# A change to a kernel

A Trainium2 kernel in raw Bass for eight cores. Each change is traced through the code before it is run; then its result is given, and at the end why.

## The inputs

The reference program's inputs, by name, type and shape, before any split over the cores:

~~~text
x: float32 [2, 512, 1024]
ctx_4096: float32 [2, 1024, 1024]
L0_attn_Wq: float32 [1024, 1024]
L0_attn_Wk: float32 [1024, 1024]
L0_attn_Wv: float32 [1024, 1024]
L0_attn_Wo: float32 [1024, 1024]
L0_xattn_x1_scale: float32 [1]
L0_xattn_x1_zp: float32 [1]
L0_xattn_x2_scale: float32 [1]
L0_xattn_x2_zp: float32 [1]
L0_ffn_gate_w: float32 [2752, 1024]
L0_ffn_up_w: float32 [2752, 1024]
L0_ffn_down_w: float32 [1024, 2752]
L0_ffn_gate_a: float32 [16, 1024]
L0_ffn_gate_b: float32 [2752, 16]
L0_ffn_up_a: float32 [16, 1024]
L0_ffn_up_b: float32 [2752, 16]
L0_ffn_down_a: float32 [16, 2752]
L0_ffn_down_b: float32 [1024, 16]
~~~

## The kernel

This version passes the check below. Parts that the changes do not touch are left out, as marked.

~~~python
import numpy as np
import concourse.bass as bass
from concourse import mybir
F32 = mybir.dt.float32
F32R = mybir.dt.float32r
BF16 = mybir.dt.bfloat16
FP16 = mybir.dt.float16
ALU = mybir.AluOpType
ACT = mybir.ActivationFunctionType
AX = mybir.AxisListType
NCORES = 8
P = 128
BATCH, SEQ, D = 2, 512, 1024
NK = D // P
KC = SEQ // P
NH, HD = 32, 32
HG = P // HD
NG = NH // HG
HALF = 512
# ... lines 20 to 26 left out
P_SCALE = 8192.0
ROUND = float(1.5 * 2 ** 23)
QMID, QMAX = 128.0, 255.0
KCH = 4
# ... lines 31 to 33 left out
DCOL = ((0, 346, 346), (346, 348, 348), (694, 346, 330))
LAST_BANKS = (2, 0, 1)
LAST_TILES = -(-LASTW // P)
SLOT = 2 * DW
# ... lines 38 to 40 left out
NATT = O0 + 4
def _ffn_chunks():
    order, gate, up, down = [], {}, {}, {}
    n = NATT
# ... lines 45 to 61 left out
NCH = NATT + len(FFN)
# ... lines 63 to 65 left out
LOW = ["G" if c < 2 or O0 <= c < NATT else "V" for c in range(NCH)]
RAW_CYCLE = ["e4", "b1", "e0", "e1", "e2", "e3", "b2", "b3", "e5", "e6", "e7", "b4", "b0"]
def raw_slot(c):
    return f"b{c % BASE_RAW}" if c < NATT else RAW_CYCLE[(c - NATT) % len(RAW_CYCLE)]
# ... lines 70 to 74 left out
QUARTERS = 4
SCORE_LAG, TURN_LAG, AV_LAG = 7, 9, 10
SUM_LAG, NORM_LAG = 13, 14
HIGH_SLOT = {O0 - 2: (4, 5, 6, 7), O0 - 1: (8, 9, 10, 11), O0: (16, 17, 18, 19), O0 + 1: (20, 21, 22, 23), O0 + 2: (24, 25, 26, 27),
             O0 + 3: (28, 29, 30, 31), O0 + 4: (32, 32, 33, 33), O0 + 5: (36, 36, 37, 37), O0 + 6: (39, 39, 40, 40)}
LOW_SLOT = {9: (4, 4, 4, 4), 10: (8, 10, 12, 14), 11: (16, 18, 20, 22), NATT: (34, 35, 36, 37),
            NATT + 1: (38, 39, 40, 40), NATT + 2: (42, 43)}
OUT_SLOT = [[32, 33, 34, 35, 37, 39, 42], [35, 36, 37, 38, 39, 40, 41]]
RESIDUAL_SLOT = [36, 38]
# ... lines 84 to 90 stand in the diff
def scored(i):
    first = i - SCORE_LAG
    return (first, first + 1) if first % 2 == 0 and 0 <= first < NH else ()
def loaded_count(c):
    users = RAW_USERS[raw_slot(c)]
    return sum(32 if K0 <= n < O0 else 16 for n in users[:users.index(c) + 1])
UNITS = [(0, 0), (0, 1), (1, 0), (1, 1), (0, 2), (0, 3), (1, 2), (1, 3)]
UNITS += [(c, t) for c in range(2, NCH) if not K0 <= c < O0 for t in range(KC if c in (4, 5) else 1)]
def used_count(c, t=None):
# ... lines 100 to 102 left out
def wait(eng, sem, count):
    if count > 0:
        eng.wait_ge(sem, count)
class Memory:
    def __init__(self, nc, start):
        self.nc, self.top = nc, start
    def new(self, name, shape, dt):
        size = int(np.prod(shape[1:])) * (2 if dt in (BF16, FP16) else 4)
        at = self.top
        self.top += -(-size // 32) * 32
        return self.nc.alloc_sbuf_tensor_at(name, shape, dt, offset=at), at
    def over(self, at, name, shape, dt):
        return self.nc.alloc_sbuf_tensor_at(name, shape, dt, offset=at)
def build_program(nc):
    x_in = nc.dram_tensor("x", (KC, P, D), F32, kind="ExternalInput").ap()
    ctx_in = nc.dram_tensor("ctx", (NK, P, D), F32, kind="ExternalInput").ap()
    tab_in = nc.dram_tensor("tab", (P, P + 2 * HD + 2 * KC * HD), F32, kind="ExternalInput").ap()
    quant_in = nc.dram_tensor("quant", (4,), F32, kind="ExternalInput").ap()
    watt = nc.dram_tensor("watt", (NATT, P, KCH, HALF), F32, kind="ExternalInput").ap()
# ... lines 122 to 124 left out
    gu_a = nc.dram_tensor("gu_a", (P, NK, R3), F32, kind="ExternalInput").ap()
# ... lines 126 to 129 left out
    xT_hi, at_region = mem.new("xT_hi", [P, NK, SEQ], F32R)
    xT_lo, _ = mem.new("xT_lo", [P, NK, SEQ], F32R)
# ... lines 132 to 140 left out
    assert at_region + 4 * SLOT * 3 <= at_region + 8 * NK * SEQ <= at_region + 4 * SLOT * 4
# ... lines 142 to 144 left out
    for i in range(BASE_RAW):
        one, at = mem.new(f"base_raw{i}", [P, SLOT], F32)
        base_raw.append(one)
        base_lo.append(mem.over(at, f"base_lo{i}", [P, SLOT], F32R))
    w_hi, _ = mem.new("w_hi", [P, NW, SLOT], F32R)
    q2, at_q2 = mem.new("q2", [P, NK, D], BF16)
# ... lines 151 to 166 left out
    a_raw = mem.over(at_pT, "a_raw", [P, NK, R3], F32)
    a_hi = mem.over(at_pT + 4 * NK * R3, "a_hi", [P, NK, R3], F32R)
    a_lo = mem.over(at_pT + 8 * NK * R3, "a_lo", [P, NK, R3], F32R)
# ... lines 170 to 173 left out
    xres, _ = mem.new("xres", [P, D], F32)
    attn, at_attn = mem.new("attn", [P, D], F32)
    xn = mem.over(at_attn, "xn", [P, D], F32)
    angles = mem.over(at_attn, "angles", [P, 2, KC, HG, HD], F32)
    sil = mem.over(at_attn, "sil", [P, HALF], F32)
    hid = mem.over(at_attn + 4 * HALF, "hid", [P, HALF], F32)
# ... lines 180 to 186 left out
    code = mem.over(at_rope_k, "code", [P, D], BF16)
    q1T = mem.over(at_rope_k + 2 * D, "q1T", [P, NK, P], BF16)
    tab, _ = mem.new("tab_sb", [P, P + 2 * HD + 2 * KC * HD], F32)
    ident_b, _ = mem.new("ident_b", [P, P], BF16)
    ones, _ = mem.new("ones", [P, P], BF16)
# ... lines 192 to 195 left out
    mv, _ = mem.new("mv", [P, KC + 2, 2], F32)
    var, _ = mem.new("var", [P, KC + 2], F32)
    dev, _ = mem.new("dev", [P, KC + 2], F32)
    rstd, _ = mem.new("rstd", [P, KC + 2], F32)
# ... lines 200 to 203 left out
    warm, _ = mem.new("warm", [P, 2], F32)
# ... lines 205 to 211 left out
    S1, Z1, S2, Z2, R1, R2, D1, D2, S12, S12D1, KDD, CSC, CBI = (scal[:, i:i + 1] for i in range(13))
    bank = [nc.alloc_psum_tensor(f"bank{i}", [P, HALF], F32) for i in range(8)]
# ... lines 214 to 223 left out
    def width(c):
        if c < NATT:
            return KCH * HALF
        kind, b, _ = FFN[c - NATT]
        return {"g": KCH * HALF, "u": KCH * HALF, "gu": KCH * 2 * LASTW}.get(kind, 2 * DW)
    def chunk_source(c):
        if c < NATT:
            return watt[c]
        kind, b, i = FFN[c - NATT]
# ... lines 233 to 235 left out
    sem = nc.alloc_semaphore
    x_loaded = [[sem(f"x_loaded{t}_{h}") for h in range(2)] for t in range(KC)]
    tab_loaded, quant_loaded = sem("tab_loaded"), sem("quant_loaded")
    c_loaded = [sem(f"c_loaded{i}") for i in range(NCR)]
    raw_loaded = {s: sem(f"raw_loaded_{s}") for s in RAW_USERS}
    a_loaded, db_loaded = sem("a_loaded"), sem("db_loaded")
    gb_loaded = [sem(f"gb_loaded{i}") for i in range(2)]
    stored = sem("stored")
    first_hi_made, w_hi_made, used = sem("first_hi_made"), sem("w_hi_made"), sem("used")
    low_made = {"V": sem("low_made_vector"), "G": sem("low_made_pool")}
    dve_seq, const_made, eps_made, scal_made = (sem(n) for n in ("dve_seq", "const_made", "eps_made", "scal_made"))
    ln_var, ln_dev, ln_rstd = sem("ln_var"), sem("ln_dev"), sem("ln_rstd")
    ln_x = [sem("ln_x_by_vector"), sem("ln_x_by_scalar")]
    x_turned, x_hi_made, x_lo_made = sem("x_turned"), sem("x_hi_made"), sem("x_lo_made")
    rope_ab, rope_c = sem("rope_ab"), sem("rope_c")
    angles_made, angles_turned, rope_k_made, keys_made, k_swapped, k_sin, k_cos, k_sum, k_hi, k_lo = (sem(n) for n in (
        "angles_made", "angles_turned", "rope_k_made", "keys_made", "k_swapped", "k_sin", "k_cos", "k_sum", "k_hi", "k_lo"))
    rope_turned, rope_hi, rope_lo = sem("rope_turned"), sem("rope_hi"), sem("rope_lo")
    v1_made, v_rest, v2_made, v3_made = (sem(n) for n in ("v1_made", "v_rest", "v2_made", "v3_made"))
    c_scaled, c_rounded, c_coded = sem("c_scaled"), sem("c_rounded"), sem("c_coded")
    score_done, max_made, exp_done = sem("score_done"), sem("max_made"), sem("exp_done")
    p_turned, p_hi_made, p_lo_made, av_done = (sem(n) for n in ("p_turned", "p_hi_made", "p_lo_made", "av_done"))
    rinv_made, o_summed, o_normed = sem("rinv_made"), sem("o_summed"), sem("o_normed")
# ... lines 259 to 266 stand in the diff
    sil_made, hid_made = sem("sil_made"), sem("hid_made")
    h_turned, h_hi_made, h_lo_made = sem("h_turned"), sem("h_hi_made"), sem("h_lo_made")
    t2_made, t2_turned, t2_hi, t2_lo, lora_done, t2_done = (sem(n) for n in ("t2_made", "t2_turned", "t2_hi", "t2_lo", "lora_done", "t2_done"))
    y_added, y_done = sem("y_added"), sem("y_done")
    X_BANK = [(6, 7), (4, 5)]
    Q_BANK = [4, 7]
    S_BANK = [4, 5]
    O_BANK = 7
    Y_BANK = [0, 1]
    P_BANK = [6, 2]
    A_BANK = 3
    C_BANK = [2, 3]
# ... lines 279 to 283 left out
    def gate_bank(b):
        return 2 * (b % 2)
    def up_bank(b):
        return 2 * (b % 2) + (b < NB - 1)
# ... lines 288 to 290 left out
    with block:
        @block.sync
        def _(sp):
            def load_chunk(c):
# ... lines 295 to 309 left out
                src = chunk_source(c)
                if K0 <= c < O0:
                    pair = c - K0
                    at = slice(2 * P * (pair % 2), 2 * P * (pair % 2 + 1))
                    for i in range(2):
                        sp.dma_start(raw(c)[:, 8 * P * i:8 * P * (i + 1)].rearrange("p (k c) -> p k c", k=KCH),
                                     watt[K0 + 2 * (pair // 2) + i][:, :, at]).then_inc(raw_loaded[s], 16)
                elif src is not None:
                    sp.dma_start(raw(c)[:, 0:width(c)], src.rearrange("p k c -> p (k c)")).then_inc(raw_loaded[s], 16)
                else:
                    _, b, i = FFN[c - NATT]
# ... lines 321 to 323 left out
            def load_context(i):
                wait(sp, c_coded, i - NCR + 1)
# ... lines 326 to 333 left out
            for t in range(KC):
                for h in range(2):
                    cols = slice(h * HALF, (h + 1) * HALF)
                    sp.dma_start((xtile[t] if t else xres)[:, cols], x_in[t][:, cols]).then_inc(x_loaded[t][h], 16)
# ... lines 338 to 357 left out
            for c in range(NATT, NCH):
                if c == after_attention:
                    sp.wait_ge(av_done, NH)
                    sp.dma_start(a_raw[:, :, :], gu_a).then_inc(a_loaded, 16)
                if c == NATT + len(RAW_CYCLE):
                    sp.wait_ge(prod_done, 2)
# ... lines 364 to 368 left out
            for i, j in enumerate(LAST_BANKS):
                at, _, n = DCOL[j]
                sp.wait_ge(y_done, i + 1)
                sp.dma_start(out[:, at:at + n], xres[:, at:at + n]).then_inc(stored, 16)
            sp.wait_ge(stored, 16 * len(DCOL))
        @block.tensor
        def _(pe):
# ... lines 376 to 392 left out
            def project(c, t, parts=(0, 1, 2)):
                kind, h, i = PROJ[c]
                dst = bank[Q_BANK[h] if kind == "q" else t][:, :]
# ... lines 396 to 399 left out
            def turn_x(t):
                for h in range(2):
                    pe.wait_ge(ln_x[t % 2], 2 * (t // 2) + h + 1)
                    wait(pe, x_lo_made, 2 * (t - 2) + h + 1 if t >= 2 else 0)
# ... lines 404 to 440 left out
            def score(pair):
# ... lines 442 to 444 left out
                wait(pe, exp_done, pair[0])
                pe.wait_ge(k_lo, g + 1)
                for n, (q, k) in enumerate(((qT_hi, kT_hi), (qT_hi, kT_lo), (qT_lo, kT_hi))):
                    for i in pair:
                        rows = slice(HD * (i % HG), HD * (i % HG + 1))
# ... lines 450 to 453 left out
            def turn_prob(i):
                pe.wait_ge(exp_done, i + 1)
                wait(pe, p_lo_made, i - 1)
# ... lines 457 to 462 left out
            def attend(i):
# ... lines 464 to 468 left out
                if i % HG == 0:
                    wait(pe, o_summed, i // HG)
                dst = bank[O_BANK][:, 3 * HD * (i % HG):3 * HD * (i % HG + 1)]
                for c in range(KC):
                    high = (pT_hi, 3 * HD)
                    low = (pT_lo, 2 * HD)
                    for part, n in ((high, low) if c == 0 else (low, high)):
                        last = pe.matmul(dst[:, 0:n], part[:, i % NPT, c * P:(c + 1) * P], vp[i // HH][:, c, i % HH, 0:n],
                                         start=(c == 0 and n == 3 * HD), stop=(c == KC - 1 and n == 3 * HD))
                last.then_inc(av_done, 1)
            def turn_attn(g):
# ... lines 480 to 482 left out
                wait(pe, a_lo_made, g)
                pe.transpose(bank[A_BANK][:, 0:P], attn[:, g * P:(g + 1) * P], ident).then_inc(a_turned, 1)
            def output_product(g, h):
# ... lines 486 to 490 left out
                    weights_hi(c)
                    weights_lo(c)
                hi, lo = weights(c, HALF)
                for part, (a, w) in enumerate(((aT_hi, hi), (aT_lo, hi), (aT_hi, lo))):
                    last = pe.matmul(bank[Y_BANK[h]][:, :], a[:, g, :], w[:, k, :], start=(g == 0 and part == 0),
                                     stop=False)
                if k == KCH - 1:
                    last.then_inc(used, 1)
# ... lines 499 to 505 stand in the diff
                    hi, lo = weights(c, HALF)
                    a, w = ((aT_hi, hi), (aT_lo, hi), (aT_hi, lo))[part]
                    last = pe.matmul(bank[Y_BANK[h]][:, :], a[:, g, :], w[:, k, :], start=False, stop=(part == 1))
                    if part == 1:
                        last.then_inc(used, 1)
            def add_residual(h):
                pe.wait_ge(x_loaded[0][h], 16)
                pe.matmul(bank[Y_BANK[h]][:, :], ident, xres[:, h * HALF:(h + 1) * HALF], start=False, stop=False)
            def column_sums(h, part):
                for k in range(KCH * part, KCH * (part + 1)):
                    last = pe.matmul(bank[S_BANK[h]][:, :], ones[:, :], q2[:, k, h * HALF:(h + 1) * HALF],
                                     start=(k == 0), stop=(k == NK - 1))
                if part == 1:
                    last.then_inc(col_done, 1)
            def keep_warm(n, idle_bank):
                for _ in range(n):
                    pe.matmul(bank[idle_bank][:, 0:P], ones[:, :], ones[:, :], start=True, stop=True)
            pe.wait_ge(const_made, 1)
            keep_warm(WARM[0], 0)
# ... lines 525 to 555 left out
            for i in range(NSLOT):
# ... lines 557 to 572 left out
                    attend(i - AV_LAG)
                if at_slot(i, NORM_LAG) is not None:
                    turn_attn(at_slot(i, NORM_LAG))
                if i == COLUMN_SLOT:
                    pe.wait_ge(c_coded, NK)
                    pe.wait_ge(exp_done, NH)
                    column_sums(0, 0)
            last_output_product(NG - 1)
            column_sums(0, 1)
# ... lines 582 to 605 stand in the diff
                for k in range(KCH):
                    last = pe.transpose(bank[4 + h][:, k * P:(k + 1) * P],
                                        xn[:, (KCH * h + k) * P:(KCH * h + k + 1) * P], ident)
                last.then_inc(x3_turned, 1)
            def lora_inputs():
                pe.wait_ge(ga_lo, 1)
                pe.wait_ge(x3_lo_made, 2)
                for n, (a, xT) in enumerate(((a_hi, x3T_hi), (a_hi, x3T_lo), (a_lo, x3T_hi))):
                    for k in range(NK):
                        last = pe.matmul(bank[6][0:R3, 0:P], a[:, k, :], xT[:, k, :],
                                         start=(n == 0 and k == 0), stop=(n == 2 and k == NK - 1))
                last.then_inc(t_done, 1)
            def gate_or_up(b, first, dst, n, parts):
                for i in range(2):
                    c = first + i
                    weights_hi(c)
                    for part in range(3):
                        if first == GATE[0] and part < 2:
                            pe.wait_ge((x3_hi_made, x3_lo_made)[part], i + 1)
                        last = product(c, dst[:, 0:n], lambda k: x3T_hi[:, KCH * i + k, :],
                                       lambda k: x3T_lo[:, KCH * i + k, :], n, i == 0, False, (part,))
# ... lines 627 to 636 left out
                for j, part in enumerate(parts):
                    last = pe.matmul(dst[:, j * m:(j + 1) * m], t_st[:, :], gb_st[b % 2][:, part, 0:m],
                                     start=False, stop=(j == len(parts) - 1))
                last.then_inc(used, 1)
            def turn_hidden(b):
                pe.wait_ge(hid_made, b + 1)
                wait(pe, h_lo_made, b)
                n = block_width(b)
                for m in range(-(-n // P)):
                    rows = min(P, n - m * P)
                    last = pe.transpose(bank[H_BANK][0:rows, m * P:(m + 1) * P], hid[:, m * P:m * P + rows], ident)
# ... lines 648 to 651 left out
            def lora_term(j):
                at, _, n = DCOL[j]
                pe.matmul(bank[L_BANK[j]][:, 0:n], t2_st[:, :], db_st[:, at:at + n],
                          start=(j == 2), stop=True).then_inc(lora_done, 1)
            def down_step(b, c, n, m, j):
# ... lines 657 to 660 left out
                at, cols, _ = DCOL[j]
                at += (m % 2) * DW
                h, w = (hT_lo if n == 1 else hT_hi), (low(c) if n == 2 else w_hi[:, c % NW, :])
                return pe.matmul(bank[D_BANK[j]][:, 0:cols], h[0:rows, b % 2, m, :], w[0:rows, at:at + cols],
# ... lines 665 to 693 left out
            for b in range(NB):
                if b >= 2:
                    pe.wait_ge(hid_made, b - 1)
# ... lines 697 to 719 left out
        def _(act):
            def split_high(c):
# ... lines 722 to 725 left out
                nc.scalar.activation(w_hi[:, c % NW, 0:width(c)], raw(c)[:, 0:width(c)], ACT.Copy).then_inc(w_hi_made, 1)
# ... lines 727 to 735 left out
            def root(k, n, m=1):
                act.wait_ge(ln_var, k)
                nc.scalar.activation(dev[:, n:n + m], mv[:, n:n + m, 1], ACT.Sqrt, bias=eps[:, :]).then_inc(ln_dev, 1)
            def normalise(t):
                act.wait_ge(ln_rstd, t // 2 + 1)
                for h in range(2):
                    cols = slice(h * HALF, (h + 1) * HALF)
                    nc.scalar.activation(xtile[t][:, cols], xtile[t][:, cols], ACT.Identity, scale=rstd[:, t:t + 1],
                                         bias=shift[:, t:t + 1]).then_inc(ln_x[1], 1)
            def x_high(t):
                for h in range(2):
                    act.wait_ge(x_turned, 2 * t + h + 1)
                    nc.scalar.activation(xT_hi[:, KCH * h:KCH * (h + 1), t * P:(t + 1) * P],
                                         bank[X_BANK[t % 2][h]][:, :].rearrange("p (k t) -> p k t", k=KCH),
                                         ACT.Copy).then_inc(x_hi_made, 1)
            def rope_high(h):
                act.wait_ge(rope_turned, h + 1)
                nc.scalar.activation(qT_hi[:, KCH * h:KCH * (h + 1), :],
                                     bank[Q_BANK[h]][:, :].rearrange("p (g t) -> p g t", g=KCH),
                                     ACT.Copy).then_inc(rope_hi, 1)
            def keys_high(g):
                act.wait_ge(k_sum, g + 1)
                wait(act, score_done, HG * (g - 1))
                nc.scalar.activation(kT_hi[:, g % 2, :], bank[g % 2][:, :], ACT.Copy).then_inc(k_hi, 1)
            def value_first(v):
                h, t = v // KC, v % KC
                act.wait_ge(used, project_count("v", h, t))
                nc.scalar.activation(vp[h][:, t, :, 0:HD],
                                     bank[t][:, :].rearrange("p (h d) -> p h d", d=HD), ACT.Copy).then_inc(v1_made, 1)
            def context_affine(i):
                act.wait_ge(c_loaded[i % NCR], 16 * (i // NCR + 1))
                nc.scalar.activation(c_raw[i % NCR][:, :], c_raw[i % NCR][:, :], ACT.Relu,
                                     scale=R2, bias=Z2).then_inc(c_scaled, 1)
            def context_code(i):
                act.wait_ge(c_rounded, i + 1)
                nc.scalar.activation(q2[:, i, :], c_raw[i % NCR][:, :], ACT.Identity, bias=unround[:, :]).then_inc(c_coded, 1)
            def exponent(i):
                act.wait_ge(max_made, i + 1)
                wait(act, p_turned, i - NPROB + 1)
                nc.scalar.activation(prob[:, i % NPROB, :], bank[S_BANK[i % 2]][:, :], ACT.Exp, bias=neg_max[:, i:i + 1],
                                     accum_out=sums[:, i:i + 1]).then_inc(exp_done, 1)
            def prob_high(i):
                act.wait_ge(p_turned, i + 1)
                wait(act, av_done, i - NPT + 1)
                nc.scalar.activation(pT_hi[:, i % NPT, :], bank[p_bank(i)][:, :], ACT.Copy,
                                     scale=P_SCALE).then_inc(p_hi_made, 1)
            def attn_high(g):
                act.wait_ge(a_turned, g + 1)
                nc.scalar.activation(aT_hi[:, g, :], bank[A_BANK][:, 0:P], ACT.Copy).then_inc(a_hi_made, 1)
            act.wait_ge(const_made, 1)
            act.wait_ge(eps_made, 1)
            nc.scalar.activation(warm[:, 0:1], warm[:, 1:2], ACT.Sqrt)
            root(1, 0, 2)
            normalise(1)
# ... lines 790 to 793 left out
            normalise(3)
            act.wait_ge(tab_loaded, 16)
            nc.scalar.activation(ident_b[:, :], ident, ACT.Copy)
            x_high(2)
            x_high(3)
            nc.scalar.activation(warm[:, 0:1], warm[:, 1:2], ACT.Exp)
# ... lines 800 to 815 left out
            for i in range(2):
                act.wait_ge(angles_turned, i + 1)
                nc.scalar.activation(rope_k[:, i, :], bank[5 + i][:, :], ACT.Copy).then_inc(rope_k_made, 1)
# ... lines 819 to 826 left out
            context_affine(NK - 1)
            context_code(NK - 2)
            context_code(NK - 1)
            rope_high(1)
            for i in range(NSLOT):
# ... lines 832 to 834 left out
                    exponent(n)
                if at_slot(i, QUARTERS - 1) is not None:
                    keys_high(at_slot(i, QUARTERS - 1))
                if at_slot(i, NORM_LAG) is not None:
                    attn_high(at_slot(i, NORM_LAG))
                for c, slots in HIGH_SLOT.items():
                    for j in range(4):
                        if i == slots[j]:
                            split_quarter(c, j)
# ... lines 844 to 858 stand in the diff
            def lora_high(b):
                n = block_width(b)
                act.wait_ge(gb_loaded[b % 2], 16 * (b // 2 + 1))
                if b < 2:
                    act.wait_ge(prod_done, 2)
                else:
# ... lines 865 to 875 stand in the diff
            nc.scalar.activation(t_st[:, :], bank[6][0:R3, 0:P], ACT.Copy).then_inc(t_hi, 1)
            lora_high(1)
            def silu(b):
# ... lines 879 to 885 stand in the diff
                    act.wait_ge(used, used_count(DOWN[b - 2] + 1))
                n = block_width(b)
                for m in range(0, n, HALF if n == HALF else P):
                    rows, cols = min(P, n - m), HALF if n == HALF else P
                    last = nc.scalar.activation(hT_hi[0:rows, b % 2, :, :].rearrange("p m t -> p (m t)")[:, m:m + cols],
                                                bank[H_BANK][0:rows, m:m + cols], ACT.Copy)
                last.then_inc(h_hi_made, 1)
            for c in range(NATT + NW, NCH + NW):
                for b in range(NB):
# ... lines 895 to 902 left out
                if c == GATE[2] + NW:
                    act.wait_ge(db_loaded, 16)
                    nc.scalar.activation(db_st[:, :], db_raw[:, :], ACT.Copy).then_inc(db_hi, 1)
            hidden_high(NB - 1)
            act.wait_ge(t2_done, 1)
            _, cols, _ = DCOL[2]
            nc.scalar.activation(t2[:, :].rearrange("p (c r) -> p c r", c=3)[:, :, 0:RANK],
                                 bank[D_BANK[2]][:, cols - RANK:cols].unsqueeze(1).broadcast_to([P, 3, RANK]),
                                 ACT.Copy).then_inc(t2_made, 1)
            act.wait_ge(t2_turned, 1)
            nc.scalar.activation(t2_st[:, :], bank[H_BANK][0:R3, 0:P], ACT.Copy).then_inc(t2_hi, 1)
        @block.gpsimd
        def _(pool):
            def split_low(c):
                if LOW[c] == "G":
                    pool.wait_ge(*high_count(c))
                    n = width(c)
                    nc.gpsimd.tensor_tensor(low(c)[:, 0:n], raw(c)[:, 0:n], w_hi[:, c % NW, 0:n].bitcast(F32),
                                            ALU.subtract).then_inc(low_made["G"], 1)
            def split_low_quarters(c):
                pool.wait_ge(*high_count(c))
                n = width(c) // 4
                for j in range(4):
                    cols = slice(j * n, (j + 1) * n)
                    last = nc.gpsimd.tensor_tensor(low(c)[:, cols], raw(c)[:, cols], w_hi[:, c % NW, cols].bitcast(F32),
                                                   ALU.subtract)
                last.then_inc(low_made["G"], 1)
            def keys_sine(g):
# ... lines 931 to 933 left out
                nc.gpsimd.tensor_tensor(k_rot[:, g % 2, :], k_rot[:, g % 2, :], rope_k[:, 1, :], ALU.mult).then_inc(k_sin, 1)
            def value_third(v):
                h, t = v // KC, v % KC
                pool.wait_ge(v2_made, v + 1)
                nc.gpsimd.tensor_tensor(vp[h][:, t, :, 2 * HD:3 * HD],
                                        rope[:, v % 4 // 2, v % 2, :].rearrange("p (h d) -> p h d", d=HD),
                                        vp[h][:, t, :, HD:2 * HD], ALU.subtract).then_inc(v3_made, 1)
# ... lines 941 to 949 left out
        def _(dve):
            links = [0]
            def link(ins):
                links[0] += 1
                ins.then_inc(dve_seq, 1)
                dve.wait_ge(dve_seq, links[0])
            def split_low(c):
                if LOW[c] == "V":
                    dve.wait_ge(*high_count(c))
                    n = width(c)
                    nc.vector.tensor_tensor(low(c)[:, 0:n], raw(c)[:, 0:n], w_hi[:, c % NW, 0:n].bitcast(F32),
                                            ALU.subtract).then_inc(low_made["V"], 1)
            def split_low_quarter(c, j):
                dve.wait_ge(*high_count(c))
                n = width(c) // 4
                cols = slice(j * n, (j + 1) * n)
                last = nc.vector.tensor_tensor(low(c)[:, cols], raw(c)[:, cols], w_hi[:, c % NW, cols].bitcast(F32), ALU.subtract)
                if j == 3:
# ... lines 968 to 979 stand in the diff
                link(nc.vector.reciprocal(rstd[:, at], dev[:, at]))
                if m == 1:
                    nc.vector.scalar_tensor_tensor(out=newt[:, at], in0=rstd[:, at], scalar=var[:, at], in1=rstd[:, at],
                                                   op0=ALU.mult, op1=ALU.mult)
                    link(nc.vector.tensor_scalar(dev[:, at], rstd[:, at], -0.5, factor, ALU.mult, ALU.mult))
                else:
                    link(nc.vector.tensor_tensor(newt[:, at], rstd[:, at], rstd[:, at], ALU.mult))
                    link(nc.vector.tensor_tensor(newt[:, at], newt[:, at], var[:, at], ALU.mult))
                    link(nc.vector.tensor_scalar(newt[:, at], newt[:, at], -0.5, 1.5, ALU.mult, ALU.add))
            def norm_scale(n, m=1):
                return nc.vector.tensor_tensor(rstd[:, n:n + m], rstd[:, n:n + m], newt[:, n:n + m], ALU.mult)
            def norm_step(n, dst):
                return nc.vector.scalar_tensor_tensor(out=dst, in0=newt[:, n:n + 1], scalar=-3.0, in1=dev[:, n:n + 1],
                                                      op0=ALU.add, op1=ALU.mult)
            def normalise(n, dst, src):
                for h in range(2):
# ... lines 996 to 1001 stand in the diff
                    dst = (slice(None), slice(KCH * h, KCH * (h + 1)), slice(t * P, (t + 1) * P))
                    nc.vector.tensor_tensor(xT_lo[dst], bank[X_BANK[t % 2][h]][:, :].rearrange("p (k t) -> p k t", k=KCH),
                                            xT_hi[dst].bitcast(F32), ALU.subtract).then_inc(x_lo_made, 1)
            def rope_products(h):
                dve.wait_ge(used, project_count("q", h, 0))
                dve.wait_ge(v3_made, KC * (h + 1))
                src = bank[Q_BANK[h]][:, :].rearrange("p (h d) -> p h d", d=HD)
                a = rope[:, h, 0, :].rearrange("p (h d) -> p h d", d=HD)
                b = rope[:, h, 1, :].rearrange("p (h d) -> p h d", d=HD)
                nc.vector.tensor_tensor(a, src, cos_q.unsqueeze(1).broadcast_to([P, HH, HD]), ALU.mult)
                half = HD // 2
                for to, frm in ((0, half), (half, 0)):
                    last = nc.vector.tensor_tensor(b[:, :, to:to + half], src[:, :, frm:frm + half],
                                                   sin_q[:, to:to + half].unsqueeze(1).broadcast_to([P, HH, half]), ALU.mult)
                last.then_inc(rope_ab, 1)
                dve.wait_ge(rope_ab, h + 1)
                nc.vector.tensor_tensor(rope[:, h, 0, :], rope[:, h, 0, :], rope[:, h, 1, :], ALU.add).then_inc(rope_c, 1)
            def rope_low(h):
                dve.wait_ge(rope_hi, h + 1)
                at = slice(KCH * h, KCH * (h + 1))
                nc.vector.tensor_tensor(qT_lo[:, at, :], bank[Q_BANK[h]][:, :].rearrange("p (g t) -> p g t", g=KCH),
                                        qT_hi[:, at, :].bitcast(F32), ALU.subtract).then_inc(rope_lo, 1)
            def keys_swap(g):
# ... lines 1025 to 1029 left out
                nc.vector.tensor_tensor(bank[g % 2][:, :], bank[g % 2][:, :], rope_k[:, 0, :], ALU.mult).then_inc(k_cos, 1)
            def keys_sum(g):
                dve.wait_ge(k_sin, g + 1)
                dve.wait_ge(k_cos, g + 1)
                nc.vector.tensor_tensor(bank[g % 2][:, :], bank[g % 2][:, :], k_rot[:, g % 2, :], ALU.add).then_inc(k_sum, 1)
            def keys_low(g):
                dve.wait_ge(k_hi, g + 1)
                nc.vector.tensor_tensor(kT_lo[:, g % 2, :], bank[g % 2][:, :], kT_hi[:, g % 2, :].bitcast(F32),
                                        ALU.subtract).then_inc(k_lo, 1)
            def value_parts(v):
# ... lines 1040 to 1042 left out
                wait(dve, v3_made, v - 3)
                if v == KC:
                    dve.wait_ge(rope_turned, 1)
                nc.vector.tensor_tensor(rest, bank[t][:, :].rearrange("p (h d) -> p h d", d=HD), vp[h][:, t, :, 0:HD],
                                        ALU.subtract).then_inc(v_rest, 1)
                dve.wait_ge(v_rest, v + 1)
                nc.vector.tensor_copy(vp[h][:, t, :, HD:2 * HD], rest).then_inc(v2_made, 1)
            def context_round(i):
                dve.wait_ge(c_scaled, i + 1)
                nc.vector.tensor_scalar(c_raw[i % NCR][:, :], c_raw[i % NCR][:, :], QMAX, ROUND,
                                        ALU.min, ALU.add).then_inc(c_rounded, 1)
# ... lines 1054 to 1057 left out
            def prob_low(i):
                dve.wait_ge(p_hi_made, i + 1)
                nc.vector.scalar_tensor_tensor(out=pT_lo[:, i % NPT, :], in0=bank[p_bank(i)][:, :], scalar=P_SCALE,
                                               in1=pT_hi[:, i % NPT, :], op0=ALU.mult, op1=ALU.subtract).then_inc(p_lo_made, 1)
            def attn_sums(g):
                dve.wait_ge(av_done, HG * (g + 1))
                nc.vector.tensor_reduce(attn[:, g * P:(g + 1) * P].rearrange("p (j d) -> p j d", d=HD),
                                        bank[O_BANK][:, 0:3 * P].rearrange("p (j c d) -> p j d c", c=3, d=HD),
                                        AX.X, ALU.add).then_inc(o_summed, 1)
            def attn_norm(g):
# ... lines 1068 to 1070 left out
                dst = attn[:, g * P:(g + 1) * P].rearrange("p (j d) -> p j d", d=HD)
                nc.vector.scalar_tensor_tensor(out=dst, in0=dst, scalar=1.0 / P_SCALE,
                                               in1=rinv[:, heads].unsqueeze(2).broadcast_to([P, HG, HD]),
                                               op0=ALU.mult, op1=ALU.mult).then_inc(o_normed, 1)
# ... lines 1075 to 1104 left out
            def attn_low(g):
                dve.wait_ge(a_hi_made, g + 1)
                nc.vector.tensor_tensor(aT_lo[:, g, :], bank[A_BANK][:, 0:P], aT_hi[:, g, :].bitcast(F32),
                                        ALU.subtract).then_inc(a_lo_made, 1)
            nc.vector.memset(warm[:, :], 1.0)
            nc.vector.memset(ones[:, :], 1.0).then_inc(const_made, 1)
# ... lines 1111 to 1113 left out
            def load_stats(t):
                for h in range(2):
                    dve.wait_ge(x_loaded[t][h], 16)
                    last = norm_stats(t, xtile[t] if t else xres, h)
                link(last)
            def tile_scales(t):
                norm_root(t // 2 + 1, t, 2)
                link(norm_scale(t, 2))
                nc.vector.tensor_tensor(shift[:, t + 1:t + 2], shift[:, t + 1:t + 2], rstd[:, t + 1:t + 2], ALU.mult).then_inc(ln_rstd, 1)
                normalise(t, xtile[t], xtile[t] if t else xres)
# ... lines 1124 to 1138 left out
            nc.vector.tensor_tensor(S12, S1, S2, ALU.mult)
            nc.vector.tensor_scalar(D1, Z1, -1.0, QMID, ALU.mult, ALU.add)
            link(nc.vector.tensor_scalar(D2, Z2, -1.0, QMID, ALU.mult, ALU.add))
            nc.vector.tensor_tensor(S12D1, S12, D1, ALU.mult)
            link(nc.vector.tensor_tensor(KDD, D1, D2, ALU.mult))
            link(nc.vector.tensor_scalar(KDD, KDD, float(D), None, ALU.mult))
# ... lines 1145 to 1169 left out
            context_round(NK - 1)
            for i in range(NSLOT):
                attention_slot(i)
            n2, n3 = KC, KC + 1
            for h in range(2):
                dve.wait_ge(used, used_count(O0 + 2 + h))
                ins = nc.vector.bn_stats(stats[:, n2, h, :], bank[Y_BANK[h]][:, :])
            link(ins)
            norm_root(3, n2, factor=R1)
# ... lines 1179 to 1189 stand in the diff
                nc.vector.tensor_scalar(code[:, cols], xn[:, cols], ROUND, ROUND + QMID,
                                        ALU.add, ALU.subtract).then_inc(coded, 1)
# ... lines 1192 to 1208 stand in the diff
                link(nc.vector.scalar_tensor_tensor(out=xres[:, cols], in0=bank[C_BANK[h]][:, :], scalar=S12, in1=xres[:, cols],
# ... lines 1210 to 1227 stand in the diff
                rows = slice(0, 32)
                nc.vector.tensor_tensor(gb_st[b % 2][rows, :, 0:n], gb_raw[b % 2][rows, :, 0:n],
                                        gb_st[b % 2][rows, :, 0:n].bitcast(F32), ALU.subtract).then_inc(gb_lo, 1)
            split_low_quarter(NATT + 2, 3)
            split_low(NATT + 3)
            lora_low(0)
            for h in range(2):
                cols = slice(h * HALF, (h + 1) * HALF)
                ins = nc.vector.tensor_scalar(xres[:, cols], xres[:, cols], KDD, None, ALU.add)
            link(ins)
            dve.wait_ge(t_hi, 1)
            nc.vector.tensor_tensor(t_st[64:R3, :], bank[6][64:R3, 0:P], t_st[64:R3, :].bitcast(F32), ALU.subtract).then_inc(t_lo, 1)
            split_low(NATT + 4)
            lora_low(1)
            def hidden(b):
                dve.wait_ge(sil_made, b + 1)
                dve.wait_ge(used, used_count(UP[b] + 1))
# ... lines 1245 to 1251 stand in the diff
                for m in range(0, n, HALF if n == HALF else P):
                    rows, cols = min(P, n - m), HALF if n == HALF else P
                    hi = hT_hi[0:rows, b % 2, :, :].rearrange("p m t -> p (m t)")[:, m:m + cols]
                    lo = hT_lo[0:rows, b % 2, :, :].rearrange("p m t -> p (m t)")[:, m:m + cols]
                    last = nc.vector.tensor_tensor(lo, bank[H_BANK][0:rows, m:m + cols], hi.bitcast(F32), ALU.subtract)
                last.then_inc(h_lo_made, 1)
            for c in range(NATT + NW, NCH + NW):
                for b in range(NB):
                    if c == UP[b] + NW + (b < NB - 1):
# ... lines 1261 to 1267 left out
                if c == GATE[2] + NW:
                    dve.wait_ge(db_hi, 1)
                    nc.vector.tensor_tensor(db_st[0:32, :], db_raw[0:32, :], db_st[0:32, :].bitcast(F32),
                                            ALU.subtract).then_inc(db_lo, 1)
# ... lines 1272 to 1274 left out
            at, _, n = DCOL[2]
            nc.vector.tensor_tensor(xres[:, at:at + n], xres[:, at:at + n], bank[D_BANK[2]][:, 0:n], ALU.add).then_inc(y_added, 1)
            dve.wait_ge(t2_hi, 1)
            nc.vector.tensor_tensor(t2_st[64:R3, :], bank[H_BANK][64:R3, 0:P], t2_st[64:R3, :].bitcast(F32), ALU.subtract).then_inc(t2_lo, 1)
            dve.wait_ge(y_added, 1)
            for i, j in enumerate(LAST_BANKS):
                at, _, n = DCOL[j]
                dve.wait_ge(lora_done, i + 1)
                nc.vector.tensor_tensor(xres[:, at:at + n], xres[:, at:at + n], bank[L_BANK[j]][:, 0:n], ALU.add).then_inc(y_done, 1)
def _arrange(inputs):
# ... lines 1285 to 1303 left out
    o["gu_a"] = np.concatenate([ga, ga, ga]).T.reshape(NK, P, R3).transpose(1, 0, 2)
    def three(w, at):
        z = np.zeros((3, 32, w.shape[1]), w.dtype)
        z[:, at:at + RANK] = w
# ... lines 1308 to 1317 left out
    for core in range(NCORES):
# ... lines 1319 to 1334 left out
~~~

## The check

Each version is built for the chip and then run in the instruction-level simulator with its race detector on. The run must end, and the outputs must be finite and agree with the reference within bounds. A version can fail by a data race, a semaphore race, a deadlock, NaN or inf, wrong values, a read of memory that it has not written, or a refusal by the build. The simulator fills memory that was never written with NaN and refuses most reads of bytes that still belong to an earlier tile. The race detector takes semaphore waits and drains, with what follows from them, as order. Queue order serves between TensorE's matmuls and transposes, except in the row-tile case below; on another engine it does not order a compute instruction's write after an earlier compute instruction's read, whatever the distance. It also counts as data races, when nothing orders them, two engines on one PSUM bank and 32-partition quadrant, reads included; two matmuls from different row tiles of one tiling mode into one bank and quadrant; and two Pool instructions in which different Q7 cores both read or both write the same 16 partitions, the cores being counted from each operand's start partition. A wait on an engine's compute instruction covers its earlier compute instructions. Most reads of SBUF or PSUM bytes last written under another tensor's name are refused, padding included.

## Change 1, to the kernel above

~~~diff
--- before.py
+++ after.py
@@ -84,7 +84,7 @@
 COLUMN_SLOT = 42
 KEY_SLOTS = QUARTERS * NG
 NSLOT = 44
-WARM = (140, 20, 65)
+WARM = (140, 20, 38)
 def at_slot(i, lag):
     n = (i - lag) // HG
     return n if (i - lag) % HG == 0 and 0 <= n < NG else None
@@ -259,8 +259,9 @@
     a_turned, a_hi_made, a_lo_made = sem("a_turned"), sem("a_hi_made"), sem("a_lo_made")
     col_done, col_made = sem("col_done"), sem("col_made")
     code_affine, code_scaled, coded = sem("code_affine"), sem("code_scaled"), sem("coded")
-    code_turned, q1_out = sem("code_turned"), [sem("q1_out0"), sem("q1_out1")]
+    code_turned, q1_out = sem("code_turned"), sem("q1_out")
     row_done, prod_done = sem("row_done"), sem("prod_done")
+    x3_scaled = sem("x3_scaled")
     x3_turned, x3_hi_made, x3_lo_made = sem("x3_turned"), sem("x3_hi_made"), sem("x3_lo_made")
     ga_hi, ga_lo, t_done, t_hi, t_lo = (sem(n) for n in ("ga_hi", "ga_lo", "t_done", "t_hi", "t_lo"))
     gb_hi, gb_lo, db_hi, db_lo = sem("gb_hi"), sem("gb_lo"), sem("db_hi"), sem("db_lo")
@@ -499,7 +500,7 @@
             def last_output_product(g):
                 pe.wait_ge(a_hi_made, g + 1)
                 k = g % KCH
-                for h, part in ((0, 0), (0, 2), (1, 0), (0, 1), (1, 2), (1, 1)):
+                for h, part in ((0, 0), (0, 2), (0, 1), (1, 0), (1, 2), (1, 1)):
                     c = O0 + 2 * (g // KCH) + h
                     if part == 1:
                         pe.wait_ge(a_lo_made, g + 1)
@@ -582,24 +583,34 @@
             column_sums(1, 0)
             column_sums(1, 1)
             keep_warm(WARM[1], 2)
-            for h in range(2):
-                pe.wait_ge(coded, h + 1)
-                for k in range(KCH):
-                    last = pe.transpose(bank[6 + h][:, :].bitcast(BF16)[:, k * P:(k + 1) * P],
-                                        code[:, (KCH * h + k) * P:(KCH * h + k + 1) * P], ident_b[:, :])
+            def turn_codes(i):
+                pe.wait_ge(coded, i + 1)
+                wait(pe, q1_out, i - 1)
+                for k in range(2 * i, 2 * i + 2):
+                    last = pe.transpose(bank[6 + i % 2][:, :].bitcast(BF16)[:, k % 2 * P:(k % 2 + 1) * P],
+                                        code[:, k * P:(k + 1) * P], ident_b[:, :])
                 last.then_inc(code_turned, 1)
-            for h in range(2):
-                for half in range(2):
-                    if h == 0:
-                        pe.wait_ge(q1_out[half], 1)
-                    if (h, half) == (0, 1):
-                        for k in range(NK):
-                            last = pe.matmul(bank[6][:, 0:2], q1T[:, k, :], ones[:, 0:2], start=(k == 0), stop=(k == NK - 1))
-                        last.then_inc(row_done, 1)
-                    for k in range(KCH * half, KCH * (half + 1)):
-                        last = pe.matmul(bank[C_BANK[h]][:, :], q1T[:, k, :], q2[:, k, h * HALF:(h + 1) * HALF],
-                                         start=(k == 0), stop=(k == NK - 1))
-                last.then_inc(prod_done, 1)
+            def code_product(i, h):
+                pe.wait_ge(q1_out, i + 1)
+                for k in range(2 * i, 2 * i + 2):
+                    last = pe.matmul(bank[C_BANK[h]][:, :], q1T[:, k, :], q2[:, k, h * HALF:(h + 1) * HALF],
+                                     start=(k == 0), stop=(k == NK - 1))
+                if i == 3:
+                    last.then_inc(prod_done, 1)
+            turn_codes(0)
+            turn_codes(1)
+            code_product(0, 0)
+            turn_codes(2)
+            code_product(0, 1)
+            turn_codes(3)
+            code_product(1, 0)
+            code_product(2, 0)
+            code_product(3, 0)
+            for k in range(NK):
+                last = pe.matmul(bank[6][:, 0:2], q1T[:, k, :], ones[:, 0:2], start=(k == 0), stop=(k == NK - 1))
+            last.then_inc(row_done, 1)
+            for i in range(1, 4):
+                code_product(i, 1)
             keep_warm(WARM[2], 7)
             for h in range(2):
                 pe.wait_ge(ln_x[0], KC + h + 1)
@@ -844,15 +855,20 @@
                 if i == NH + 9:
                     nc.scalar.activation(warm[:, 0:1], warm[:, 1:2], ACT.Sqrt)
             root(3, KC)
-            for h in range(2):
+            def column_copy(h):
                 act.wait_ge(col_done, h + 1)
                 nc.scalar.activation(colsum[:, h * HALF:(h + 1) * HALF], bank[S_BANK[h]][:, :], ACT.Copy).then_inc(col_made, 1)
+            column_copy(0)
             act.wait_ge(code_affine, 1)
             cols = slice(HALF, D)
             nc.scalar.activation(xn[:, cols], bank[Y_BANK[1]][:, :], ACT.Identity, scale=CSC, bias=CBI).then_inc(code_scaled, 1)
-            act.wait_ge(code_turned, 1)
-            nc.scalar.activation(q1T[:, 0:KCH, :], bank[6][:, :].bitcast(BF16)[:, 0:HALF].rearrange("p (k t) -> p k t", k=KCH),
-                                 ACT.Copy).then_inc(q1_out[0], 1)
+            for i in range(4):
+                act.wait_ge(code_turned, i + 1)
+                nc.scalar.activation(q1T[:, 2 * i:2 * i + 2, :],
+                                     bank[6 + i % 2][:, :].bitcast(BF16)[:, 0:2 * P].rearrange("p (k t) -> p k t", k=2),
+                                     ACT.Copy).then_inc(q1_out, 1)
+                if i == 0:
+                    column_copy(1)
             act.wait_ge(a_loaded, 16)
             nc.scalar.activation(a_hi[:, :, :], a_raw[:, :, :], ACT.Copy).then_inc(ga_hi, 1)
             split_high(NATT + 3)
@@ -865,11 +881,11 @@
                     act.wait_ge(used, used_count(UP[b - 2] + 1))
                 nc.scalar.activation(gb_st[b % 2][:, :, 0:n], gb_raw[b % 2][:, :, 0:n], ACT.Copy).then_inc(gb_hi, 1)
             root(4, KC + 1)
-            nc.scalar.activation(warm[:, 0:1], warm[:, 1:2], ACT.Silu)
             for h in range(2):
                 act.wait_ge(x3_turned, h + 1)
                 nc.scalar.activation(x3T_hi[:, KCH * h:KCH * (h + 1), :],
                                      bank[4 + h][:, :].rearrange("p (k t) -> p k t", k=KCH), ACT.Copy).then_inc(x3_hi_made, 1)
+            nc.scalar.activation(warm[:, 0:1], warm[:, 1:2], ACT.Silu)
             lora_high(0)
             split_high(NATT + 4)
             act.wait_ge(t_done, 1)
@@ -879,7 +895,10 @@
                 act.wait_ge(used, used_count(GATE[b] + 1))
                 wait(act, hid_made, b)
                 n = block_width(b)
-                nc.scalar.activation(sil[:, 0:n], bank[gate_bank(b)][:, 0:n], ACT.Silu).then_inc(sil_made, 1)
+                if b == 0:
+                    act.wait_ge(x3_scaled, 1)
+                nc.scalar.activation(sil[:, 0:n], bank[gate_bank(b)][:, 0:n], ACT.Silu,
+                                     scale=rstd[:, KC + 1:KC + 2]).then_inc(sil_made, 1)
             def hidden_high(b):
                 act.wait_ge(h_turned, b + 1)
                 if b >= 2:
@@ -968,12 +987,14 @@
                     last.then_inc(low_made["V"], 1)
             def norm_stats(n, src, h):
                 return nc.vector.bn_stats(stats[:, n, h, :], src[:, h * HALF:(h + 1) * HALF])
-            def norm_root(k, n, m=1, factor=1.0):
+            def norm_root(k, n, m=1, factor=1.0, meanwhile=None):
                 at = slice(n, n + m)
                 for i in range(n, n + m):
                     last = nc.vector.bn_aggr(mv[:, i, :], stats[:, i, :, :].rearrange("p h c -> p (h c)"))
                 last.then_inc(ln_var, 1)
                 dve.wait_ge(ln_var, k)
+                if meanwhile:
+                    meanwhile()
                 nc.vector.tensor_scalar(shift[:, at], mv[:, at, 0], -1.0, None, ALU.mult)
                 link(nc.vector.tensor_scalar(var[:, at], mv[:, at, 1], EPS, None, ALU.add))
                 dve.wait_ge(ln_dev, k)
@@ -996,6 +1017,11 @@
                     cols = slice(h * HALF, (h + 1) * HALF)
                     nc.vector.tensor_scalar(dst[:, cols], src[:, cols], mv[:, n, 0:1], rstd[:, n:n + 1],
                                             ALU.subtract, ALU.mult).then_inc(ln_x[0], 1)
+            def centre(n, dst, src):
+                for h in range(2):
+                    cols = slice(h * HALF, (h + 1) * HALF)
+                    nc.vector.tensor_scalar(dst[:, cols], src[:, cols], mv[:, n, 0:1], None,
+                                            ALU.subtract).then_inc(ln_x[0], 1)
             def x_low(t):
                 for h in range(2):
                     dve.wait_ge(x_hi_made, 2 * t + h + 1)
@@ -1179,11 +1205,11 @@
             link(norm_step(n2, CSC))
             nc.vector.scalar_tensor_tensor(out=CBI, in0=shift[:, n2:n2 + 1], scalar=CSC, in1=Z1,
                                            op0=ALU.mult, op1=ALU.add).then_inc(code_affine, 1)
-            for h in range(2):
-                cols = slice(h * HALF, (h + 1) * HALF)
-                if h == 0:
-                    dve.wait_ge(code_affine, 1)
-                    link(nc.vector.tensor_scalar(xn[:, cols], bank[Y_BANK[0]][:, :], CSC, CBI, ALU.mult, ALU.add))
+            dve.wait_ge(code_affine, 1)
+            for i in range(4):
+                cols = slice(i * HALF // 2, (i + 1) * HALF // 2)
+                if i < 2:
+                    link(nc.vector.tensor_scalar(xn[:, cols], bank[Y_BANK[0]][:, cols], CSC, CBI, ALU.mult, ALU.add))
                 else:
                     dve.wait_ge(code_scaled, 1)
                 link(nc.vector.tensor_scalar(xn[:, cols], xn[:, cols], 0.0, QMAX, ALU.max, ALU.min))
@@ -1192,17 +1218,9 @@
             for h in range(2):
                 cols = slice(h * HALF, (h + 1) * HALF)
                 dve.wait_ge(col_made, h + 1)
-                if h == 1:
-                    dve.wait_ge(code_turned, 2)
-                    nc.vector.tensor_copy(q1T[:, KCH:NK, :],
-                                          bank[7][:, :].bitcast(BF16)[:, 0:HALF].rearrange("p (k t) -> p k t", k=KCH)
-                                          ).then_inc(q1_out[1], 1)
                 ins = nc.vector.scalar_tensor_tensor(out=xres[:, cols], in0=colsum[:, cols], scalar=S12D1, in1=bank[Y_BANK[h]][:, :],
                                                      op0=ALU.mult, op1=ALU.add)
             link(ins)
-            dve.wait_ge(ga_hi, 1)
-            nc.vector.tensor_tensor(a_lo[:, :, :], a_raw[:, :, :], a_hi[:, :, :].bitcast(F32),
-                                    ALU.subtract).then_inc(ga_lo, 1)
             for h in range(2):
                 cols = slice(h * HALF, (h + 1) * HALF)
                 dve.wait_ge(prod_done, h + 1)
@@ -1210,18 +1228,20 @@
                                                     op0=ALU.mult, op1=ALU.add))
                 ins = norm_stats(n3, xres, h)
             link(ins)
-            norm_root(4, n3)
-            link(norm_step(n3, rstd[:, n3:n3 + 1]))
-            normalise(n3, xn, xres)
-            dve.wait_ge(row_done, 1)
-            link(nc.vector.tensor_scalar(KDD, bank[6][:, 0:1], D2, KDD, ALU.mult, ALU.add))
-            link(nc.vector.tensor_scalar(KDD, KDD, S12, None, ALU.mult))
-            split_low_quarter(NATT + 2, 2)
+            norm_root(4, n3, meanwhile=lambda: centre(n3, xn, xres))
+            norm_step(n3, rstd[:, n3:n3 + 1]).then_inc(x3_scaled, 1)
             for h in range(2):
                 dve.wait_ge(x3_hi_made, h + 1)
                 dst = (slice(None), slice(KCH * h, KCH * (h + 1)))
                 nc.vector.tensor_tensor(x3T_lo[dst], bank[4 + h][:, :].rearrange("p (k t) -> p k t", k=KCH),
                                         x3T_hi[dst].bitcast(F32), ALU.subtract).then_inc(x3_lo_made, 1)
+            dve.wait_ge(row_done, 1)
+            link(nc.vector.tensor_scalar(KDD, bank[6][:, 0:1], D2, KDD, ALU.mult, ALU.add))
+            link(nc.vector.tensor_scalar(KDD, KDD, S12, None, ALU.mult))
+            dve.wait_ge(ga_hi, 1)
+            nc.vector.tensor_tensor(a_lo[:, :, :], a_raw[:, :, :], a_hi[:, :, :].bitcast(F32),
+                                    ALU.subtract).then_inc(ga_lo, 1)
+            split_low_quarter(NATT + 2, 2)
             def lora_low(b):
                 n = block_width(b)
                 dve.wait_ge(gb_hi, b + 1)
@@ -1245,7 +1265,8 @@
                 wait(dve, h_turned, b)
                 n = block_width(b)
                 at = 0 if b < NB - 1 else n
-                nc.vector.tensor_tensor(hid[:, 0:n], sil[:, 0:n], bank[up_bank(b)][:, at:at + n], ALU.mult).then_inc(hid_made, 1)
+                nc.vector.scalar_tensor_tensor(out=hid[:, 0:n], in0=bank[up_bank(b)][:, at:at + n], scalar=rstd[:, KC + 1:KC + 2],
+                                               in1=sil[:, 0:n], op0=ALU.mult, op1=ALU.mult).then_inc(hid_made, 1)
             def hidden_low(b):
                 dve.wait_ge(h_hi_made, b + 1)
                 n = block_width(b)
~~~

### Trace

1. Hunks in order.
 - `WARM` third entry 65→38.
 - Semaphores: `q1_out` goes from a list of two to one; `x3_scaled` is new.
 - `last_output_product`: order of (h, part) pairs, banks 0 and 1.
 - PE: `turn_codes`/`code_product` replace the transposes and products; banks 6, 7, 2, 3; `coded`, `q1_out`, `code_turned`, `row_done`, `prod_done`.
 - ACT: `column_copy` split in two; four q1T copies; the Silu warm-up moves after the x3 copies; `silu` gains a scale.
 - DVE: `meanwhile`, `centre`, quarter code loop; q1T copy removed; `a_lo`, KDD and `split_low_quarter(NATT + 2, 2)` move down; `hidden` becomes `scalar_tensor_tensor`.

2. `last_output_product`, g = 7, k = 3. The order is now (0,0),(0,2),(0,1),(1,0),(1,2),(1,1). Per bank, part 1 is still last and carries `stop=(part == 1)`. `used` still rises for h=0 and then h=1, so `used_count(O0 + 2 + h)` keeps its meaning. DVE may read bank 0 while PE fills bank 1: different banks, so no conflict.

3. Code loop on DVE. i=0: cols 0:256, i=1: 256:512, both from `bank[Y_BANK[0]][:, cols]`, in range. i=2, 3: cols 512:768 and 768:1024 of `xn`, after `dve.wait_ge(code_scaled, 1)`. ACT reads bank 1 meanwhile and DVE reads bank 0. Each in-place step is linked, and the `code` write raises `coded`, to 4 at the end. CSC and CBI are covered by `dve.wait_ge(code_affine, 1)`.

4. PE, run by hand.
 - turn(0): coded≥1, bank 6, k=0,1. turn(1): coded≥2, count 0 skipped, bank 7, k=2,3.
 - product(0,0): q1_out≥1, bank 2, start at k=0.
 - turn(2): coded≥3, q1_out≥1, bank 6 again. Can it overwrite what ACT is still reading? The i=0 copy is the increment to 1, so it is done.
 - product(0,1): bank 3, start. turn(3): q1_out≥2, so bank 7's copy is done.
 - product(1,0), (2,0), (3,0): q1_out≥2, 3, 4; stop at k=7 and `prod_done` = 1.
 - Row sums write `bank[6][:, 0:2]`. ACT's last read of bank 6 is i=2, the increment to 3, and q1_out≥4 has been waited for. `row_done` = 1.
 - product(1..3,1): `prod_done` = 2. `keep_warm` on bank 7 follows the i=3 copy.
 Bank 3 was A_BANK; its last reader `attn_low` is behind the `a_lo_made` wait. Bank 2 was warmed by PE itself. The two accumulation groups lie in different banks, so by the Trainium skill's PSUM page neither `start` clears the other's bits.

5. ACT copies: `bank[6 + i % 2]` as BF16, columns 0:256 viewed as [P,2,128], into `q1T[:, 2i:2i+2, :]`, so 0..7 for i=0..3. All eight slots are written under q1T before their reads. The PE transposes write 256 contiguous bf16 values, an even aligned run, so the skill's pairing of 2-byte transpose elements harms nothing. ACT on one of banks 6/7 and PE on the other never meet in one bank.

6. Does `column_copy(1)` after code copy 0 close a cycle? It needs col_done≥2, which PE raises before any `turn_codes`. Copy 0 needs coded≥1, which DVE raises before `dve.wait_ge(col_made, h + 1)`. DVE runs through coded=4 with only `code_scaled`, which ACT raises before copy 0. No cycle. Bank 5 has no other user then.

7. `norm_root(4, n3, meanwhile=...)`. `dve.wait_ge(ln_var, 4)` orders mv; xres was linked. `centre` writes xn; its earlier readers are DVE's code steps (ordered through `coded`→PE→`prod_done`). `ln_x[0]` has 4 increments from tiles 0 and 2, and `centre` gives 5 and 6, matching `KC + h + 1`. ACT's root needs only ln_var≥4, so `ln_dev` arrives. `norm_step` reads newt and dev behind the link, which covers both writers.

8. Is x3 without rstd still right? Gate, up and both LoRA parts are linear in x3T, and rstd is per token, the output partition. Gate gets `scale=rstd[:, KC + 1:KC + 2]` before Silu, with the affine ahead of the function (Trainium skill, ScalarE page). Up is multiplied by the same scalar in `hidden`. norm_step gives (newt−3)·(−0.5·r) = r(1.5−0.5·newt), the factor being 1.0. The high/low split is relative, so unscaled values lose nothing.

9. Who orders rstd for its readers? ACT: `act.wait_ge(x3_scaled, 1)` at b=0, later blocks follow. DVE `hidden` waits on `sil_made`, which follows ACT's wait on x3_scaled. `hidden` has one PSUM tensor, one SBUF tensor and an SBUF [P,1] scalar, all starting at partition 0: legal. sil and hid overlay xn, whose last reads are the transposes behind x3_turned, ahead of the gate product.

10. KDD now reads bank 6 after x3_lo_made=2. Can `lora_inputs` overwrite bank 6 first? It waits `ga_lo` as well as x3_lo_made, and a_lo now comes after the two linked KDD steps: `pe.wait_ge(ga_lo, 1)` closes it. Gate and up banks 0–3 and transposes on 4, 5 leave bank 6 alone meanwhile. The later xres+KDD add follows links, and its earlier reader `centre` is ordered through x3_hi_made.

11. Moved waits: ACT raises ga_hi before `root(4, KC + 1)`, independently of DVE's later place. The removed `code_turned≥2` wait on DVE belonged to the removed copy. `low_made["V"]` keeps its order, as quarter 2 still precedes quarter 3. ACT's x3 copies need no Silu table, and Sqrt is used before the warm-up. The SP load waits are partly left out; those printed, `c_coded`, `prod_done` ≥ 2 and `av_done`, are still met, and the row sums precede the second `prod_done` on PE.

12. Every suspicion closed on a printed line. The riskiest access is the late read of bank 6 for KDD against `lora_inputs`, closed by `pe.wait_ge(ga_lo, 1)` with a_lo placed after the links. The forecast is that the version passes; residual doubt lies in the left-out load code and overlays.

Verdict before the run: it passes the check (chance of passing: 88 in 100).

### Result

The version passed the check. It also gave the right result on a Trainium2 chip.

## Why change 1 passed

A near version failed with a data race:

~~~text
PsumBankConflict: PSUM bank conflict (core 0): PE WRITE(bank6) and the earlier DVE READ(bank6) both use PSUM bank 6, partitions 0-31, and nothing orders them: the earlier instruction is DVE instruction #286 and engine PE is only synchronized with DVE instructions through #285.
[cut]
~~~

From that version to this one:

~~~diff
--- before.py
+++ after.py
@@ -1236,10 +1236,10 @@
                 nc.vector.tensor_tensor(x3T_lo[dst], bank[4 + h][:, :].rearrange("p (k t) -> p k t", k=KCH),
                                         x3T_hi[dst].bitcast(F32), ALU.subtract).then_inc(x3_lo_made, 1)
+            dve.wait_ge(row_done, 1)
+            link(nc.vector.tensor_scalar(KDD, bank[6][:, 0:1], D2, KDD, ALU.mult, ALU.add))
+            link(nc.vector.tensor_scalar(KDD, KDD, S12, None, ALU.mult))
             dve.wait_ge(ga_hi, 1)
             nc.vector.tensor_tensor(a_lo[:, :, :], a_raw[:, :, :], a_hi[:, :, :].bitcast(F32),
                                     ALU.subtract).then_inc(ga_lo, 1)
-            dve.wait_ge(row_done, 1)
-            link(nc.vector.tensor_scalar(KDD, bank[6][:, 0:1], D2, KDD, ALU.mult, ALU.add))
-            link(nc.vector.tensor_scalar(KDD, KDD, S12, None, ALU.mult))
             split_low_quarter(NATT + 2, 2)
             def lora_low(b):
~~~

The place most easily broken is PSUM bank 6 between DVE's KDD read and PE's `lora_inputs`. DVE reads `bank[6][:, 0:1]` for KDD only after the x3T_lo writes, so `pe.wait_ge(x3_lo_made, 2)` no longer covers that read. `lora_inputs` then writes `bank[6][0:R3, 0:P]`. What orders them is `pe.wait_ge(ga_lo, 1)`: the `a_lo` subtraction that raises `ga_lo` stands after the two linked KDD steps, and each `link` makes DVE wait for its own instruction. A wait on an engine's compute instruction also covers its earlier compute instructions, as the check states.

The near version put the `a_lo` subtraction, with `ga_lo`, before the KDD lines. Both waits of `lora_inputs` could then be met with the KDD read unfinished. Its message fits: PE WRITE(bank6) against DVE READ(bank6), PE synchronized only through #285 while the reader is #286. That #285 is the `a_lo` subtraction is likely; the message gives only numbers. The Trainium skill's PSUM page says a TensorE write and a VectorE access in one bank and quadrant at once raise a collision, so the order is also needed on the chip; no chip run of the near version is shown.

The passing order ran clean in the simulator, and separately gave the right result on a Trainium2 chip.

The trace in hindsight. The forecast was right. Step 10 decided it: it asked whether `lora_inputs` could overwrite bank 6 before the KDD read and closed that with `pe.wait_ge(ga_lo, 1)`, the line on which the near version's fault turns. The recounts hold: `q1_out` reaches 4, `prod_done` 2, `ln_x[0]` 5 and 6 from `centre`. Step 7 rests partly on left-out lines for the calls behind the first 4 increments of `ln_x[0]`, and step 11 on the left-out load code. The pass in the simulator settles the doubt of step 12 about loads and overlays for that check.

To carry over. When a DVE read of a PSUM bank is moved later, find the next PE write to that bank and check that a wait of PE covers the moved read, as one on a semaphore raised by a DVE compute instruction at or after the moved read does, directly or through another engine's waits.
